# A change to a kernel

A Trainium2 kernel in raw Bass. Each change is traced through the code before it is run; then its result is given, and at the end why.

## The inputs

From the reference program:

~~~python
kernel_name = 'mk_flamingo_gated_d1_seqx_r8_214b67'
~~~

The reference program's inputs, by name, type and shape:

~~~text
x: float32 [32, 64, 256]
ctx_2048: float32 [32, 64, 256]
g_xattn: float32 [1]
g_ffn: float32 [1]
L0_xattn_Wq: float32 [512, 64]
L0_xattn_Wkv: float32 [1024, 64]
L0_xattn_Wout: float32 [64, 512]
L0_xattn_bout: float32 [64]
L0_ffn_gate_w: float32 [8, 256]
L0_ffn_w1: float32 [8, 128, 256]
L0_ffn_w2: float32 [8, 256, 128]
L0_ffn_w3: float32 [8, 128, 256]
L0_ffn_ws1: float32 [128, 256]
L0_ffn_ws2: float32 [256, 128]
L0_ffn_ws3: float32 [128, 256]
~~~

## The kernel

This version passes the check below. Parts that the changes do not touch are left out, as marked.

~~~python
from contextlib import ExitStack
import numpy as np
import concourse.bass as bass
from concourse import mybir
F32 = mybir.dt.float32
F32R = mybir.dt.float32r
ALU = mybir.AluOpType
ACT = mybir.ActivationFunctionType
AX = mybir.AxisListType
P = 128
B, C, N = 32, 64, 256
HEADS, DH = 8, 64
E_ROUTED, INTER = 8, 128
EXPERTS = E_ROUTED + 1
D = N
PAIRS = B // 2
JB = N // P
DB = D // P
EPS = 1e-5
CHUNK = 512
TILES = CHUNK // P
CHUNKS = B * C // CHUNK
W_COLS = EXPERTS * (2 * DB * INTER + D)
W_STEP = W_COLS // B
RING = ["G0", "G1", "U0", "G2", "G3", "S0", "S1", "S2", "S3", "U1", "S4", "S5", "S6", "S7"]
RN = len(RING)
K_ID, K_HEAD, K_PAIR, K_FOLD, K_DEN, K_RANK = 0, 128, 136, 648, 712, 776
K_COLS = 784
def constants():
    k = np.zeros((P, K_COLS), np.float32)
    k[:, K_ID:K_ID + P] = np.eye(P)
    for h in range(HEADS):
        k[C + h, K_HEAD + h] = 1
        row = 32 * (h % 4) + h // 4
        at = K_PAIR + P * (h // 2) + C * (h % 2)
        k[row, at:at + C] = 1
    k[:, K_FOLD:K_FOLD + C] = np.vstack([np.eye(C), np.eye(C)])
    k[:, K_DEN:K_DEN + 32] = 1
    k[:, K_DEN + 1] = 0
    k[:, K_DEN + 32 + 1] = 1
    k[:, K_RANK:K_RANK + E_ROUTED] = E_ROUTED - np.arange(E_ROUTED)
    return k
def need(eng, sem, value):
    if not isinstance(value, int) or value > 0:
        eng.wait_ge(sem, value)
def build(nc, x, ctx_in, g_xattn, g_ffn, wq, wk, wv, woT, bout, gateT, w_all, consts, out):
    with ExitStack() as stack:
        def sb(name, shape, dt=F32):
            return stack.enter_context(nc.sbuf_tensor(name, shape, dt))
        def bank(name):
            return stack.enter_context(nc.psum_tensor(name, [P, 512], F32))
        def sem(name):
            return stack.enter_context(nc.semaphore(name))
        kst = sb("kst", [P, K_COLS])
        ident_r = sb("ident_r", [P, P], F32R)
        pair_r = sb("pair_r", [P, HEADS // 2, P], F32R)
        mhl = sb("mhl", [P, HEADS, P], F32R)
        nhl = sb("nhl", [P, HEADS, C], F32R)
        gates = sb("gates", [P, 2])
        tg = sb("tg", [P, 2])
# ... lines 61 to 70 left out
        x1 = sb("x1", [P, PAIRS, D])
# ... lines 72 to 82 left out
        def attn_sb(name, shape, dt=F32):
            return attention.enter_context(nc.sbuf_tensor(name, shape, dt))
# ... lines 85 to 99 left out
        ex = [attn_sb(f"ex{h}", [P, JB, N]) for h in range(HEADS)]
        wq2, wk2, wv2 = (ex[h].rearrange("p b (k c) -> p (b k) c", c=2 * C).rearrange("p k (r c) -> p k r c", r=2) for h in range(3))
        wo = ex[3][:, 0, :].rearrange("p (k c) -> p k c", c=C)
        os_ = [attn_sb(f"os{q}", [P, HEADS // 2, N]) for q in range(2)]
        rz = attn_sb("rz", [P, N])
        rzh = attn_sb("rzh", [P, N], F32R)
        rzl = attn_sb("rzl", [P, N], F32R)
        acc = attn_sb("acc", [P, N])
        xr = attn_sb("xr", [P, N])
        ps = [bank("ps0"), bank("ps1")]
        pt = [bank("pt0"), bank("pt1")]
        po = [bank("po0"), bank("po1")]
        pz, pm = bank("pz"), bank("pm")
        setup_in = sem("setup_in")
        small_in = sem("small_in")
        w_in = [sem(f"w_in{q}") for q in range(2)]
        consts_done = sem("consts_done")
# ... lines 117 to 141 left out
        mt_done = sem("mt_done")
        st_done = sem("st_done")
        exp_done = sem("exp_done")
        av_done = sem("av_done")
        z_done = sem("z_done")
        os_done = sem("os_done")
        recip_done = sem("recip_done")
        rzh_done = sem("rzh_done")
        rzl_done = sem("rzl_done")
        rb_done = sem("rb_done")
        mul_done = sem("mul_done")
        add_done = sem("add_done")
        sum_done = sem("sum_done")
        y_done = sem("y_done")
        xr_done = sem("xr_done")
        res_done = sem("res_done")
        bnt_done = sem("bnt_done")
# ... lines 159 to 167 left out
        lg_done = sem("lg_done")
# ... lines 169 to 182 left out
        def body_loop(eng, step, finish):
            step(0, 0)
            step(0, 1)
            with eng.Fori(1, PAIRS - 1) as it:
                step(it, 0)
                step(it, 1)
            step(PAIRS - 1, 0)
            step(PAIRS - 1, 1)
            finish()
        def known(v, limit):
            return not isinstance(v, int) or v < limit
        block = attention.enter_context(nc.Block())
        @block.sync
        def _(sp):
            def load(b, q, b_after):
                need(sp, xn_done, b_after)
                for r in (0, C):
                    sp.dma_start(raw_x[q][r:r + C, :], x[bass.ds(b, 1), :, :].rearrange("o c n -> (o c) n")).then_inc(x_in[q], 16)
                need(sp, cl_done, b_after)
                for r in (0, C):
                    sp.dma_start(raw_c[q][r:r + C, :], ctx_in[bass.ds(b, 1), :, :].rearrange("o c n -> (o c) n")).then_inc(c_in[q], 16)
            for t, w in ((wq2, wq), (wk2, wk), (wv2, wv)):
                for r in range(2):
                    sp.dma_start(t[:, :, r, :], w.rearrange("(k p) c -> p k c", p=P)).then_inc(setup_in, 16)
            sp.dma_start(wo[:, :, :], woT.rearrange("(k p) c -> p k c", p=P)).then_inc(setup_in, 16)
            sp.dma_start(kst[:, :], consts).then_inc(setup_in, 16)
            load(0, 0, 0)
            load(1, 1, 0)
            for t, g in enumerate((g_xattn, g_ffn)):
                sp.dma_start(gates[:, t:t + 1], g.rearrange("(a o) -> a o", a=1).broadcast_to([P, 1])).then_inc(small_in, 16)
            for r in (0, C):
                sp.dma_start(bo[r:r + C, :], bout.rearrange("(c o) -> c o", o=1)).then_inc(small_in, 16)
            sp.dma_start(gate_t[:, :, :], gateT.rearrange("(k p) e -> p k e", p=P)).then_inc(small_in, 16)
            def step(it, p):
                s = 2 * it + p
                need(sp, wl_done, s - 1)
                sp.dma_start(w_raw[p][:, :], w_all[:, bass.ds(s * W_STEP, W_STEP)]).then_inc(w_in[p], 16)
                if known(s + 2, B):
                    load(s + 2, p, s + 1)
                if p == 0:
                    need(sp, res_done, 2 * it)
                    sp.dma_start(xr[:, :], x[bass.ds(2 * it, 2), :, :].rearrange("b c n -> (b c) n")).then_inc(xr_in, 16)
            body_loop(sp, step, lambda: None)
        @block.tensor
        def _(pe):
            pe.wait_ge(setup_in, 16 * 8)
            for h in range(HEADS):
                r, k = DH * (h % 2), h // 2
                pe.matmul(ps[h % 2][:, P * k:P * k + P], wk2[r:r + DH, k, :, :].rearrange("d r c -> d (r c)"),
                          wq2[r:r + DH, k, :, :].rearrange("d r c -> d (r c)"), start=True, stop=True)
            for h in range(HEADS):
                r, k = DH * (h % 2), h // 2
                mm = pe.matmul(pt[h % 2][:, C * k:C * k + C], wv2[r:r + DH, k, :, :].rearrange("d r c -> d (r c)"),
                               wo[r:r + DH, k, :], start=True, stop=True)
            mm.then_inc(mprod_done, 1)
            pe.wait_ge(mhl_done, 4)
            pe.wait_ge(consts_done, 3)
# ... lines 240 to 268 left out
            def max_rows(b, free_sem, free_at):
                need(pe, max_done, 8 * b + 8)
                need(pe, free_sem, free_at)
                for ib in range(JB):
                    mm = pe.matmul(pm[:, P * ib:P * ib + P], nmax[:, ib, :], ident_r[:, :], start=True, stop=True)
                mm.then_inc(mt_filled, 1)
            def scores(s, p, h):
                if h == 0:
                    need(pe, xl_done, s + 1)
                    need(pe, mt_done, s + 1)
                    need(pe, gs_done, 4 * s + 4)
                need(pe, exp_done, 8 * s + h - 1)
                for jb in range(JB):
                    js = slice(P * jb, P * jb + P)
                    pe.matmul(pt[h % 2][:, N * jb:N * jb + N], ghl[p][:, h, js], xh[p][:, :], start=True, stop=False)
                    mm = pe.matmul(pt[h % 2][:, N * jb:N * jb + N], ghs[p][:, h, js], xlm[p][:, :], start=False, stop=True)
                mm.then_inc(st_done, 1)
            def weighted(s, p, k):
                need(pe, exp_done, 8 * s + 2 * k + 2)
                need(pe, u_done, 2 * s + 2)
                need(pe, os_done, 4 * s + k - 1)
                for jb in range(JB):
                    for r in range(2):
                        h = 2 * k + r
                        mm = pe.matmul(po[k % 2][C * r:C * r + C, 0:N], u[p][:, jb, h, :], ex[h][:, jb, :],
                                       start=(jb == 0), stop=(jb == JB - 1))
                mm.then_inc(av_done, 1)
            def denominators(s, k):
                if k == 0:
                    need(pe, recip_done, s)
                for jb in range(JB):
                    for t in range(4):
                        mm = pe.matmul(pz[32 * t:32 * t + 32, 0:N], kst[:, K_DEN + 32 * k:K_DEN + 32 * k + 32],
                                       ex[4 * k + t][:, jb, :], start=(k == 0 and jb == 0), stop=(k == 1 and jb == JB - 1))
                mm.then_inc(z_done, 1)
            def spread(f, k):
                if k == 0:
                    need(pe, rzl_done, f + 1)
                    need(pe, mt_done, f + 2 if known(f + 1, B) else B)
                else:
                    need(pe, mul_done, 2 * f + 1)
                for r in range(2):
                    o = pm[:, N * r:N * r + N]
                    pe.matmul(o, pair_r[:, 2 * k + r, :], rzh[:, :], start=True, stop=False)
                    mm = pe.matmul(o, pair_r[:, 2 * k + r, :], rzl[:, :], start=False, stop=True)
                mm.then_inc(rb_done, 1)
            def fold(f, fp):
                need(pe, sum_done, f + 1)
                need(pe, mul_done, 2 * f + 2)
                pe.matmul(pm[C * fp:C * fp + C, 0:N], kst[:, K_FOLD:K_FOLD + C], acc[:, :], start=True, stop=True).then_inc(y_done, 1)
            def turn(pair, f):
                need(pe, xn2_done, pair + 1)
                need(pe, res_done, f + 1)
                for db in range(DB):
                    mm = pe.transpose(pm[:, P * db:P * db + P], xn2[:, P * db:P * db + P], kst[:, K_ID:K_ID + P])
                mm.then_inc(tr_done, 1)
            def route(pair):
                need(pe, xt_done, pair + 1)
                for db in range(DB):
                    mm = pe.matmul(pm[:, 0:E_ROUTED], xt[:, db, :], gate_t[:, db, :], start=(db == 0), stop=(db == DB - 1))
                mm.then_inc(lg_filled, 1)
            for use in RING:
                ring(use, 0, 0)
            max_rows(0, mhl_done, 0)
            def step(it, p):
# ... lines 334 to 338 left out
                def r(*uses):
                    if nxt:
                        for use in uses:
                            ring(use, n, q)
                scores(s, p, 0)
                r("G0")
                scores(s, p, 1)
                r("G1", "U0")
                scores(s, p, 2)
                r("G2")
                if fin:
                    spread(f, 0)
                scores(s, p, 3)
                r("G3")
                weighted(s, p, 0)
                if fin:
                    spread(f, 1)
                r("S0")
                scores(s, p, 4)
                r("S1")
                scores(s, p, 5)
                r("S2")
                weighted(s, p, 1)
                denominators(s, 0)
                r("S3", "U1")
                scores(s, p, 6)
                if fin:
                    fold(f, q)
                r("S4")
                scores(s, p, 7)
                r("S5")
                if tok:
                    turn(it - 1, f)
                weighted(s, p, 2)
                r("S6", "S7")
                if tok:
                    route(it - 1)
                weighted(s, p, 3)
                if nxt:
                    if tok:
                        max_rows(n, lg_done, it)
                    else:
                        max_rows(n, res_done, s)
                denominators(s, 1)
            def finish():
                spread(B - 1, 0)
                spread(B - 1, 1)
                fold(B - 1, 1)
                turn(PAIRS - 1, B - 1)
                route(PAIRS - 1)
            body_loop(pe, step, finish)
        @block.scalar
        def _(act):
            act.wait_ge(mprod_done, 1)
            for r in range(2):
                act.activation(mhl[:, r:HEADS:2, :], ps[r][:, :].rearrange("p (k c) -> p k c", c=P), ACT.Copy).then_inc(mhi_done, 1)
            for r in range(2):
                act.activation(nhl[:, r:HEADS:2, :], pt[r][:, 0:4 * C].rearrange("p (k c) -> p k c", c=C), ACT.Copy).then_inc(mhi_done, 1)
            act.wait_ge(small_in, 16 * 5)
            act.activation(tg[:, :], gates[:, :], ACT.Tanh).then_inc(tanh_done, 1)
            def g_high(b, q, i):
                need(act, ring_filled, RN * b + RING.index(f"G{i}") + 1)
                src = ps[RING.index(f"G{i}") % 2]
                act.activation(ghl[q][:, 2 * i:2 * i + 2, :].rearrange("p h j -> p (h j)"), src[:, :], ACT.Copy).then_inc(gh_done, 1)
                act.activation(ghs[q][0:C, 2 * i:2 * i + 2, :].rearrange("p h j -> p (h j)"), src[0:C, :], ACT.Copy).then_inc(gs_done, 1)
            def u_out(b, q, i):
                need(act, ring_filled, RN * b + RING.index(f"U{i}") + 1)
                act.activation(u[q][:, i, :, :].rearrange("p h c -> p (h c)"), ps[RING.index(f"U{i}") % 2][:, :], ACT.Copy).then_inc(u_done, 1)
            def expo(s, h):
                need(act, st_done, 8 * s + h + 1)
                need(act, z_done, 2 * s - 1 + h // 4)
                act.activation(ex[h][:, :, :].rearrange("p b i -> p (b i)"), pt[h % 2][:, :], ACT.Exp).then_inc(exp_done, 1)
            def sums_out(s, p, k):
                need(act, av_done, 4 * s + k + 1)
                if k == 0:
                    need(act, sum_done, s - 1)
                act.activation(os_[p][:, k, :], po[k % 2][:, 0:N], ACT.Copy).then_inc(os_done, 1)
            def rz_high(f):
                need(act, recip_done, f + 1)
                need(act, rb_done, 2 * f)
                act.activation(rzh[:, :], rz[:, :], ACT.Copy).then_inc(rzh_done, 1)
            def turned(pair):
                need(act, tr_done, pair + 1)
                need(act, lg_filled, pair)
                need(act, xtl_done, pair)
                act.activation(xt[:, :, :].rearrange("p b t -> p (b t)"), pm[:, 0:D], ACT.Copy).then_inc(xt_done, 1)
                need(act, xt_done, pair + 1)
                act.activation(xth[:, :, bass.ds(P * pair, P)], xt[:, :, :], ACT.Copy).then_inc(xth_done, 1)
            for i, use in enumerate(RING):
                if use[0] == "G":
# ... lines 429 to 431 left out
            def step(it, p):
                s, q = 2 * it + p, 1 - p
                n, f = s + 1, s - 1
                nxt = known(n, B)
                fin = not isinstance(s, int) or s > 0
                tok = p == 1 and (not isinstance(it, int) or it > 0)
                expo(s, 0)
                if nxt:
                    g_high(n, q, 0)
                expo(s, 1)
                if nxt:
                    g_high(n, q, 1)
                if fin:
                    rz_high(f)
                if nxt:
                    u_out(n, q, 0)
                expo(s, 2)
                if nxt:
                    g_high(n, q, 2)
                expo(s, 3)
                if nxt:
                    g_high(n, q, 3)
                sums_out(s, p, 0)
                expo(s, 4)
                expo(s, 5)
                sums_out(s, p, 1)
                if nxt:
                    u_out(n, q, 1)
                expo(s, 6)
                expo(s, 7)
                if tok:
                    turned(it - 1)
                sums_out(s, p, 2)
                sums_out(s, p, 3)
            def finish():
                rz_high(B - 1)
                turned(PAIRS - 1)
            body_loop(act, step, finish)
        @block.vector
        def _(dve):
            dve.memset(nmax[:, :, :].bitcast(F32), 0.0).then_inc(zero_done, 1)
            for q in range(2):
                dve.memset(xlm[q][C:P, :].bitcast(F32), 0.0).then_inc(zero_done, 1)
            dve.wait_ge(setup_in, 16 * 8)
            dve.tensor_scalar(ident_r[:, :], kst[:, K_ID:K_ID + P], 1.0, None, ALU.mult).then_inc(consts_done, 1)
            dve.tensor_scalar(pair_r[:, :, :].rearrange("p k m -> p (k m)"), kst[:, K_PAIR:K_PAIR + 4 * P], 1.0, None, ALU.mult).then_inc(consts_done, 1)
            def stats(b, q, i):
                need(dve, x_in[q], 32 * i)
                dve.bn_stats(bn6[q][:, :], raw_x[q][:, :]).then_inc(bn_done, 1)
            def aggregate(b, q):
                dve.bn_aggr(mv[q][:, :], bn6[q][:, :]).then_inc(stats_done, 1)
            def norm(b, q):
                need(dve, rstd_done, b + 1)
                need(dve, st_done, 8 * (b - 1))
                dve.tensor_scalar(xh[q][:, :], raw_x[q][:, :], mv[q][:, 0:1], rstd[q][:, 0:1], ALU.subtract, ALU.mult).then_inc(xh_done, 1)
                need(dve, xl_done, b)
                dve.tensor_scalar(xn[:, :], raw_x[q][0:C, :], mv[q][0:C, 0:1], rstd[q][0:C, 0:1], ALU.subtract, ALU.mult).then_inc(xn_done, 1)
# ... lines 489 to 504 left out
            def g_low(b, q, i):
                need(dve, gh_done, 4 * b + i + 1)
                lo = ghl[q][C:P, 2 * i:2 * i + 2, :].rearrange("p h j -> p (h j)")
                dve.tensor_tensor(lo, ps[RING.index(f"G{i}") % 2][C:P, :], lo.bitcast(F32), ALU.subtract).then_inc(gl_done, 1)
            def maxima(b, h):
                k = RING.index(f"S{h}")
                need(dve, ring_filled, RN * b + k + 1)
                dve.tensor_reduce(nmax[:, :, C + h], ps[k % 2][:, :].rearrange("p (b j) -> p b j", j=N), AX.X, ALU.max, negate=True).then_inc(max_done, 1)
            def max_in(b, q):
                need(dve, mt_filled, b + 1)
                dve.tensor_copy(xlm[q][C:C + HEADS, :], pm[C:C + HEADS, 0:N]).then_inc(mt_done, 1)
            def recip(f):
                need(dve, z_done, 2 * f + 2)
                need(dve, rzl_done, f)
                dve.reciprocal(rz[:, :], pz[:, 0:N]).then_inc(recip_done, 1)
            def divide(f, fp, k):
                need(dve, rb_done, 2 * f + k + 1)
                need(dve, os_done, 4 * f + 2 * k + 2)
                o = os_[fp][:, 2 * k:2 * k + 2, :].rearrange("p k i -> p (k i)")
                dve.tensor_tensor(o, o, pm[:, :], ALU.mult).then_inc(mul_done, 1)
            def residual(f, fp, pair):
                need(dve, y_done, f + 1)
                need(dve, xr_done, pair + 1)
                rows = slice(C * fp, C * fp + C)
                dve.scalar_tensor_tensor(out=x1[rows, pair, :] if isinstance(pair, int) else x1[rows, bass.ds(pair, 1), :].rearrange("p o d -> p (o d)"),
                                         in0=pm[rows, 0:N], scalar=tg[rows, 0:1], in1=xr[rows, :], op0=ALU.mult, op1=ALU.add).then_inc(res_done, 1)
            def x1_of(pair):
                return x1[:, bass.ds(pair, 1), :].rearrange("p o d -> p (o d)")
            def token_stats(pair):
                need(dve, res_done, 2 * pair + 2)
                dve.bn_stats(bn6t[:, :], x1_of(pair)).then_inc(bnt_done, 1)
            def token_aggregate():
                dve.bn_aggr(mvt[:, :], bn6t[:, :]).then_inc(statt_done, 1)
            def token_norm(pair):
                need(dve, rstdt_done, pair + 1)
                need(dve, tr_done, pair)
                dve.tensor_scalar(xn2[:, :], x1_of(pair), mvt[:, 0:1], rstdt[:, 0:1], ALU.subtract, ALU.mult).then_inc(xn2_done, 1)
            def logits_out(pair):
                need(dve, lg_filled, pair + 1)
                dve.tensor_copy(logit[:, bass.ds(pair, 1), :].rearrange("p o e -> p (o e)"), pm[:, 0:E_ROUTED]).then_inc(lg_done, 1)
            def weights_high(s, it, p):
                cols = bass.ds(s * W_STEP, W_STEP)
                need(dve, w_in[p], 16 * (it + 1))
                dve.tensor_scalar(w_hi[:, cols], w_raw[p][:, :], 1.0, None, ALU.mult).then_inc(wh_done, 1)
# ... lines 549 to 554 left out
            def step(it, p):
                s, q = 2 * it + p, 1 - p
                n, f = s + 1, s - 1
                nxt = known(n, B)
                fin = not isinstance(s, int) or s > 0
                late = not isinstance(it, int) or it > 0
                if nxt:
                    norm(n, q)
                if p == 1 and late:
                    token_norm(it - 1)
                if fin:
                    recip(f)
                if nxt:
                    for i in range(3):
                        g_low(n, q, i)
                if fin:
                    divide(f, q, 0)
                if nxt:
                    g_low(n, q, 3)
                if fin:
                    divide(f, q, 1)
                weights_high(s, it, p)
                if nxt:
                    for h in range(4):
                        maxima(n, h)
                if fin:
                    residual(f, q, it if p == 1 else it - 1)
                if p == 0 and late:
                    token_stats(it - 1)
                if known(s + 2, B):
                    stats(s + 2, p, it + 2)
                if nxt:
                    maxima(n, 4)
                if p == 0 and late:
                    need(dve, bnt_done, it)
                if known(s + 2, B):
                    need(dve, bn_done, s + 3)
                if nxt:
                    maxima(n, 5)
                if p == 0 and late:
                    token_aggregate()
                if known(s + 2, B):
                    aggregate(s + 2, p)
                if nxt:
                    for h in range(6, 8):
                        maxima(n, h)
                if p == 1 and late:
                    logits_out(it - 1)
                if nxt:
                    max_in(n, q)
            def finish():
                recip(B - 1)
                divide(B - 1, 1, 0)
                divide(B - 1, 1, 1)
                residual(B - 1, 1, PAIRS - 1)
                token_stats(PAIRS - 1)
                need(dve, bnt_done, PAIRS)
                token_aggregate()
                token_norm(PAIRS - 1)
                logits_out(PAIRS - 1)
            body_loop(dve, step, finish)
        @block.gpsimd
        def _(pool):
# ... lines 618 to 620 left out
            def rstd_of(b, q):
                need(pool, stats_done, b + 1)
                need(pool, xn_done, b - 1)
                pool.tensor_tensor(ve[q][:, :], mv[q][:, 1:2], eps[:, :], ALU.add).then_inc(ve_done, 1)
                need(pool, ve_done, b + 1)
                pool.tensor_tensor(rstd[q][:, :], ve[q][:, :], minus_half[:, :], ALU.pow).then_inc(rstd_done, 1)
            def split_context(b, q, i):
                need(pool, c_in[q], 32 * i)
                need(pool, ring_filled, RN * (b - 2) + RING.index("U1") + 1)
                pool.tensor_tensor(ch[q][:, :], raw_c[q][:, :], zero[:, :].broadcast_to([P, N]), ALU.add).then_inc(ch_done, 1)
                need(pool, ch_done, b + 1)
                pool.tensor_tensor(cl[q][:, :], raw_c[q][:, :], ch[q][:, :].bitcast(F32), ALU.subtract).then_inc(cl_done, 1)
            def x_low(b, q):
                need(pool, xn_done, b + 1)
                need(pool, st_done, 8 * (b - 1))
                pool.tensor_tensor(xlm[q][0:C, :], xn[:, :], xh[q][0:C, :].bitcast(F32), ALU.subtract).then_inc(xl_done, 1)
            pool.wait_ge(zero_done, 6)
            split_context(0, 0, 1)
            rstd_of(0, 0)
            rstd_of(1, 1)
            x_low(0, 0)
            split_context(1, 1, 1)
            pool.wait_ge(tg_done, 1)
            def rz_low(f):
                need(pool, rzh_done, f + 1)
                pool.tensor_tensor(rzl[:, :], rz[:, :], rzh[:, :].bitcast(F32), ALU.subtract).then_inc(rzl_done, 1)
            def add_heads(f, fp):
                need(pool, mul_done, 2 * f + 2)
                o = os_[fp]
                pool.tensor_tensor(o[:, 0:2, :].rearrange("p k i -> p (k i)"), o[:, 0:2, :].rearrange("p k i -> p (k i)"),
                                   o[:, 2:4, :].rearrange("p k i -> p (k i)"), ALU.add).then_inc(add_done, 1)
                need(pool, add_done, f + 1)
                need(pool, y_done, f)
                pool.tensor_tensor(acc[:, :], o[:, 0, :], o[:, 1, :], ALU.add).then_inc(sum_done, 1)
            def weights_low(s, p):
                cols = bass.ds(s * W_STEP, W_STEP)
                need(pool, wh_done, s + 1)
                pool.tensor_tensor(w_lo[:, cols], w_raw[p][:, :], w_hi[:, cols].bitcast(F32), ALU.subtract).then_inc(wl_done, 1)
            def residual_x(it):
                need(pool, xr_in, 16 * (it + 1))
                pool.tensor_tensor(xr[:, :], xr[:, :], tgb[:, :].broadcast_to([P, N]), ALU.add).then_inc(xr_done, 1)
            def token_rstd(pair):
                need(pool, statt_done, pair + 1)
                pool.tensor_tensor(vet[:, :], mvt[:, 1:2], eps[:, :], ALU.add).then_inc(vet_done, 1)
                need(pool, vet_done, pair + 1)
                need(pool, xn2_done, pair)
                pool.tensor_tensor(rstdt[:, :], vet[:, :], minus_half[:, :], ALU.pow).then_inc(rstdt_done, 1)
            def token_low(pair):
                cols = bass.ds(P * pair, P)
                need(pool, xth_done, pair + 1)
                pool.tensor_tensor(xtl[:, :, cols], xt[:, :, :], xth[:, :, cols].bitcast(F32), ALU.subtract).then_inc(xtl_done, 1)
            def step(it, p):
                s, q = 2 * it + p, 1 - p
                n, f = s + 1, s - 1
                fin = not isinstance(s, int) or s > 0
                late = not isinstance(it, int) or it > 0
                if known(n, B):
                    x_low(n, q)
                if p == 1:
                    residual_x(it)
                if fin:
                    rz_low(f)
                    add_heads(f, q)
                weights_low(s, p)
                if known(s + 2, B):
                    split_context(s + 2, p, it + 2)
                if p == 0 and late:
                    token_rstd(it - 1)
                if known(s + 2, B):
                    rstd_of(s + 2, p)
                if p == 1 and late:
                    token_low(it - 1)
            def finish():
                rz_low(B - 1)
                add_heads(B - 1, 1)
                token_rstd(PAIRS - 1)
                token_low(PAIRS - 1)
            body_loop(pool, step, finish)
        attention.close()
        experts = stack.enter_context(ExitStack())
        def ffn_sb(name, shape, dt=F32):
            return experts.enter_context(nc.sbuf_tensor(name, shape, dt))
# ... lines 703 to 708 left out
        hs = [ffn_sb(f"hs{q}", [P, CHUNK]) for q in range(2)]
# ... lines 710 to 712 left out
        UNITS = 2 * EXPERTS
        LAG = 2
# ... lines 715 to 719 left out
        def _(sp):
            o_rows = out.rearrange("b c n -> (b c) n")
            with sp.Fori(0, CHUNKS // 2) as it:
                for half in range(2):
                    sp.wait_ge(y2_done, 2 * (UNITS * it + EXPERTS * (half + 1)))
                    for t in range(TILES):
                        tile = (2 * it + half) * TILES + t
                        sp.dma_start(o_rows[bass.ds(tile * P, P), :], x1[:, bass.ds(tile, 1), :].rearrange("p o d -> p (o d)")).then_inc(out_done, 16)
            sp.wait_ge(out_done, 16 * PAIRS)
# ... lines 729 to 764 left out
        def _(act):
            act.wait_ge(rt_done, 2)
            act.activation(score[:, :, :], left[:, :, :], ACT.Exp).then_inc(rexp_done, 1)
            with act.Fori(0, CHUNKS // 2) as it:
                for j in range(UNITS + 1):
                    if j < UNITS:
                        k = UNITS * it + j
                        act.wait_ge(hu_filled, k + 1)
                        if j >= 2:
                            act.wait_ge(hs_done, k - 1)
                        act.activation(th[j % 2][:, :], ps[j % 2][:, :], ACT.Tanh, scale=0.5).then_inc(th_done, 1)
                    if j >= 1:
                        k, r = UNITS * it + j - 1, (j - 1) % 3
                        act.wait_ge(g_done, k + 1)
                        if j - 1 >= 3:
                            act.wait_ge(y2_filled, 2 * (k - 2))
                        act.activation(gh[r][:, :], g[r][:, :], ACT.Copy).then_inc(ghi_done, 1)
# ... lines 782 to 784 left out
            def small(ins):
                ins.then_inc(rt_done, 1)
                n[0] += 1
                dve.wait_ge(rt_done, n[0])
# ... lines 789 to 833 left out
        def _(pool):
            with pool.Fori(0, CHUNKS // 2) as it:
                for j in range(UNITS):
                    k, r = UNITS * it + j, j % 3
                    pool.wait_ge(ghi_done, k + 1)
                    if j >= 3:
                        pool.wait_ge(y2_filled, 2 * (k - 2))
                    pool.tensor_tensor(gl[r][:, :], g[r][:, :], gh[r][:, :].bitcast(F32), ALU.subtract).then_inc(glo_done, 1)
def kernel(**inputs):
    from concourse import bacc
    from concourse.bass_utils import run_bass_kernel_spmd
    def get(name):
        return np.ascontiguousarray(inputs[name])
# ... lines 847 to 859 left out
    args = [nc.dram_tensor(k, a.shape, mybir.dt.from_np(a.dtype), kind="ExternalInput").ap() for k, a in arrays.items()]
    out = nc.dram_tensor("out", (B, C, N), F32, kind="ExternalOutput").ap()
# ... lines 862 to 865 left out
~~~

## The check

Each version is built for the chip and then run in the instruction-level simulator with its race detector on. The run must end, and the outputs must be finite and agree with the reference within bounds. A version can fail by a data race, a semaphore race, a deadlock, NaN or inf, wrong values, a read of memory that it has not written, or a refusal by the build. The simulator fills memory that was never written with NaN and refuses most reads of bytes that still belong to an earlier tile. The race detector takes semaphore waits and drains, with what follows from them, as order. Queue order serves between TensorE's matmuls and transposes, except in the row-tile case below; on another engine it does not order a compute instruction's write after an earlier compute instruction's read, whatever the distance. It also counts as data races, when nothing orders them, two engines on one PSUM bank and 32-partition quadrant, reads included; two matmuls from different row tiles of one tiling mode into one bank and quadrant; and two Pool instructions in which different Q7 cores both read or both write the same 16 partitions, the cores being counted from each operand's start partition. A wait on an engine's compute instruction covers its earlier compute instructions. Most reads of SBUF or PSUM bytes last written under another tensor's name are refused, padding included.

## Change 1, to the kernel above

~~~diff
--- before.py
+++ after.py
@@ -22,10 +22,11 @@
 CHUNKS = B * C // CHUNK
 W_COLS = EXPERTS * (2 * DB * INTER + D)
 W_STEP = W_COLS // B
-RING = ["G0", "G1", "U0", "G2", "G3", "S0", "S1", "S2", "S3", "U1", "S4", "S5", "S6", "S7"]
+RING = ["G0", "G1", "G2", "S0", "G3", "S1", "S2", "S3", "S4", "S5", "S6", "U0", "S7", "U1"]
 RN = len(RING)
-K_ID, K_HEAD, K_PAIR, K_FOLD, K_DEN, K_RANK = 0, 128, 136, 648, 712, 776
-K_COLS = 784
+K_ID, K_HEAD, K_FOLD, K_DEN, K_RANK, K_LOW, K_PAIR = 0, 128, 136, 200, 264, 272, 273
+K_KEPT = K_PAIR
+K_COLS = K_PAIR + HEADS // 2 * P
 def constants():
     k = np.zeros((P, K_COLS), np.float32)
     k[:, K_ID:K_ID + P] = np.eye(P)
@@ -33,11 +34,14 @@
         k[C + h, K_HEAD + h] = 1
         row = 32 * (h % 4) + h // 4
         at = K_PAIR + P * (h // 2) + C * (h % 2)
-        k[row, at:at + C] = 1
+        k[row, at:at + C] = k[row + 2, at:at + C] = 1
     k[:, K_FOLD:K_FOLD + C] = np.vstack([np.eye(C), np.eye(C)])
     k[:, K_DEN:K_DEN + 32] = 1
-    k[:, K_DEN + 1] = 0
-    k[:, K_DEN + 32 + 1] = 1
+    for row in (1, 3):
+        k[:, K_DEN + row] = 0
+        k[:, K_DEN + 32 + row] = 1
+    for t in range(4):
+        k[32 * t + 2:32 * t + 4, K_LOW] = -1
     k[:, K_RANK:K_RANK + E_ROUTED] = E_ROUTED - np.arange(E_ROUTED)
     return k
 def need(eng, sem, value):
@@ -51,7 +55,7 @@
             return stack.enter_context(nc.psum_tensor(name, [P, 512], F32))
         def sem(name):
             return stack.enter_context(nc.semaphore(name))
-        kst = sb("kst", [P, K_COLS])
+        kst = sb("kst", [P, K_KEPT])
         ident_r = sb("ident_r", [P, P], F32R)
         pair_r = sb("pair_r", [P, HEADS // 2, P], F32R)
         mhl = sb("mhl", [P, HEADS, P], F32R)
@@ -100,11 +104,13 @@
         ex = [attn_sb(f"ex{h}", [P, JB, N]) for h in range(HEADS)]
         wq2, wk2, wv2 = (ex[h].rearrange("p b (k c) -> p (b k) c", c=2 * C).rearrange("p k (r c) -> p k r c", r=2) for h in range(3))
         wo = ex[3][:, 0, :].rearrange("p (k c) -> p k c", c=C)
+        k_pair = ex[4].rearrange("p b i -> p (b i)")
+        ez = [attn_sb(f"ez{t}", [P, N]) for t in range(4)]
         os_ = [attn_sb(f"os{q}", [P, HEADS // 2, N]) for q in range(2)]
         rz = attn_sb("rz", [P, N])
         rzh = attn_sb("rzh", [P, N], F32R)
-        rzl = attn_sb("rzl", [P, N], F32R)
-        acc = attn_sb("acc", [P, N])
+        rzc = attn_sb("rzc", [P, N], F32R)
+        acc = [attn_sb(f"acc{q}", [P, N]) for q in range(2)]
         xr = attn_sb("xr", [P, N])
         ps = [bank("ps0"), bank("ps1")]
         pt = [bank("pt0"), bank("pt1")]
@@ -147,7 +153,8 @@
         os_done = sem("os_done")
         recip_done = sem("recip_done")
         rzh_done = sem("rzh_done")
-        rzl_done = sem("rzl_done")
+        rzc_done = sem("rzc_done")
+        ez_done = sem("ez_done")
         rb_done = sem("rb_done")
         mul_done = sem("mul_done")
         add_done = sem("add_done")
@@ -205,7 +212,8 @@
                 for r in range(2):
                     sp.dma_start(t[:, :, r, :], w.rearrange("(k p) c -> p k c", p=P)).then_inc(setup_in, 16)
             sp.dma_start(wo[:, :, :], woT.rearrange("(k p) c -> p k c", p=P)).then_inc(setup_in, 16)
-            sp.dma_start(kst[:, :], consts).then_inc(setup_in, 16)
+            sp.dma_start(kst[:, :], consts[:, 0:K_KEPT]).then_inc(setup_in, 16)
+            sp.dma_start(k_pair, consts[:, K_PAIR:K_COLS]).then_inc(setup_in, 16)
             load(0, 0, 0)
             load(1, 1, 0)
             for t, g in enumerate((g_xattn, g_ffn)):
@@ -219,13 +227,13 @@
                 sp.dma_start(w_raw[p][:, :], w_all[:, bass.ds(s * W_STEP, W_STEP)]).then_inc(w_in[p], 16)
                 if known(s + 2, B):
                     load(s + 2, p, s + 1)
-                if p == 0:
-                    need(sp, res_done, 2 * it)
+                if p == 1:
+                    need(sp, res_done, it)
                     sp.dma_start(xr[:, :], x[bass.ds(2 * it, 2), :, :].rearrange("b c n -> (b c) n")).then_inc(xr_in, 16)
             body_loop(sp, step, lambda: None)
         @block.tensor
         def _(pe):
-            pe.wait_ge(setup_in, 16 * 8)
+            pe.wait_ge(setup_in, 16 * 9)
             for h in range(HEADS):
                 r, k = DH * (h % 2), h // 2
                 pe.matmul(ps[h % 2][:, P * k:P * k + P], wk2[r:r + DH, k, :, :].rearrange("d r c -> d (r c)"),
@@ -294,31 +302,28 @@
                                        start=(jb == 0), stop=(jb == JB - 1))
                 mm.then_inc(av_done, 1)
             def denominators(s, k):
+                need(pe, ez_done, 8 * s + 4 * k + 4)
                 if k == 0:
                     need(pe, recip_done, s)
-                for jb in range(JB):
-                    for t in range(4):
-                        mm = pe.matmul(pz[32 * t:32 * t + 32, 0:N], kst[:, K_DEN + 32 * k:K_DEN + 32 * k + 32],
-                                       ex[4 * k + t][:, jb, :], start=(k == 0 and jb == 0), stop=(k == 1 and jb == JB - 1))
+                for t in range(4):
+                    mm = pe.matmul(pz[32 * t:32 * t + 32, 0:N], kst[:, K_DEN + 32 * k:K_DEN + 32 * k + 32],
+                                   ez[t][:, :], start=(k == 0), stop=(k == 1))
                 mm.then_inc(z_done, 1)
-            def spread(f, k):
-                if k == 0:
-                    need(pe, rzl_done, f + 1)
-                    need(pe, mt_done, f + 2 if known(f + 1, B) else B)
-                else:
-                    need(pe, mul_done, 2 * f + 1)
+            def spread(f, k, free_sem, free_at):
+                need(pe, rzc_done, f + 1)
+                need(pe, free_sem, free_at)
                 for r in range(2):
-                    o = pm[:, N * r:N * r + N]
-                    pe.matmul(o, pair_r[:, 2 * k + r, :], rzh[:, :], start=True, stop=False)
-                    mm = pe.matmul(o, pair_r[:, 2 * k + r, :], rzl[:, :], start=False, stop=True)
+                    mm = pe.matmul(pm[:, N * r:N * r + N], pair_r[:, 2 * k + r, :], rzc[:, :], start=True, stop=True)
                 mm.then_inc(rb_done, 1)
-            def fold(f, fp):
-                need(pe, sum_done, f + 1)
-                need(pe, mul_done, 2 * f + 2)
-                pe.matmul(pm[C * fp:C * fp + C, 0:N], kst[:, K_FOLD:K_FOLD + C], acc[:, :], start=True, stop=True).then_inc(y_done, 1)
-            def turn(pair, f):
+            def fold(pair, free_sem, free_at):
+                need(pe, sum_done, 2 * pair + 2)
+                need(pe, free_sem, free_at)
+                for r in range(2):
+                    mm = pe.matmul(pm[C * r:C * r + C, 0:N], kst[:, K_FOLD:K_FOLD + C], acc[r][:, :], start=True, stop=True)
+                mm.then_inc(y_done, 1)
+            def turn(pair, free_sem, free_at):
                 need(pe, xn2_done, pair + 1)
-                need(pe, res_done, f + 1)
+                need(pe, free_sem, free_at)
                 for db in range(DB):
                     mm = pe.transpose(pm[:, P * db:P * db + P], xn2[:, P * db:P * db + P], kst[:, K_ID:K_ID + P])
                 mm.then_inc(tr_done, 1)
@@ -340,51 +345,57 @@
                     if nxt:
                         for use in uses:
                             ring(use, n, q)
+                if fin:
+                    weighted(f, q, 2)
                 scores(s, p, 0)
                 r("G0")
                 scores(s, p, 1)
-                r("G1", "U0")
+                r("G1")
+                if fin:
+                    weighted(f, q, 3)
+                if tok:
+                    fold(it - 1, mt_done, s + 1)
                 scores(s, p, 2)
                 r("G2")
                 if fin:
-                    spread(f, 0)
+                    denominators(f, 1)
                 scores(s, p, 3)
-                r("G3")
+                r("S0", "G3")
                 weighted(s, p, 0)
-                if fin:
-                    spread(f, 1)
-                r("S0")
+                r("S1")
                 scores(s, p, 4)
-                r("S1")
+                r("S2")
                 scores(s, p, 5)
-                r("S2")
+                r("S3")
+                if fin:
+                    spread(f, 0, *((res_done, it) if tok else (mt_done, s + 1)))
+                r("S4")
                 weighted(s, p, 1)
+                if fin:
+                    spread(f, 1, mul_done, 2 * f + 1)
                 denominators(s, 0)
-                r("S3", "U1")
                 scores(s, p, 6)
-                if fin:
-                    fold(f, q)
-                r("S4")
+                r("S5")
                 scores(s, p, 7)
-                r("S5")
-                if tok:
-                    turn(it - 1, f)
-                weighted(s, p, 2)
-                r("S6", "S7")
+                r("S6", "U0")
+                if tok:
+                    turn(it - 1, mul_done, 2 * f + 2)
+                r("S7", "U1")
                 if tok:
                     route(it - 1)
-                weighted(s, p, 3)
                 if nxt:
                     if tok:
                         max_rows(n, lg_done, it)
                     else:
-                        max_rows(n, res_done, s)
-                denominators(s, 1)
+                        max_rows(n, mul_done, 2 * f + 2)
             def finish():
-                spread(B - 1, 0)
-                spread(B - 1, 1)
-                fold(B - 1, 1)
-                turn(PAIRS - 1, B - 1)
+                weighted(B - 1, 1, 2)
+                weighted(B - 1, 1, 3)
+                denominators(B - 1, 1)
+                spread(B - 1, 0, lg_done, PAIRS - 1)
+                spread(B - 1, 1, mul_done, 2 * B - 1)
+                fold(PAIRS - 1, mul_done, 2 * B)
+                turn(PAIRS - 1, res_done, PAIRS)
                 route(PAIRS - 1)
             body_loop(pe, step, finish)
         @block.scalar
@@ -406,7 +417,8 @@
                 act.activation(u[q][:, i, :, :].rearrange("p h c -> p (h c)"), ps[RING.index(f"U{i}") % 2][:, :], ACT.Copy).then_inc(u_done, 1)
             def expo(s, h):
                 need(act, st_done, 8 * s + h + 1)
-                need(act, z_done, 2 * s - 1 + h // 4)
+                need(act, av_done, 4 * (s - 1) + h // 2 + 1)
+                need(act, ez_done, 8 * (s - 1) + h + 1)
                 act.activation(ex[h][:, :, :].rearrange("p b i -> p (b i)"), pt[h % 2][:, :], ACT.Exp).then_inc(exp_done, 1)
             def sums_out(s, p, k):
                 need(act, av_done, 4 * s + k + 1)
@@ -415,7 +427,7 @@
                 act.activation(os_[p][:, k, :], po[k % 2][:, 0:N], ACT.Copy).then_inc(os_done, 1)
             def rz_high(f):
                 need(act, recip_done, f + 1)
-                need(act, rb_done, 2 * f)
+                need(act, rzc_done, f)
                 act.activation(rzh[:, :], rz[:, :], ACT.Copy).then_inc(rzh_done, 1)
             def turned(pair):
                 need(act, tr_done, pair + 1)
@@ -435,35 +447,38 @@
                 nxt = known(n, B)
                 fin = not isinstance(s, int) or s > 0
                 tok = p == 1 and (not isinstance(it, int) or it > 0)
+                def g_(i):
+                    if nxt:
+                        g_high(n, q, i)
+                if fin:
+                    sums_out(f, q, 2)
                 expo(s, 0)
-                if nxt:
-                    g_high(n, q, 0)
+                g_(0)
                 expo(s, 1)
-                if nxt:
-                    g_high(n, q, 1)
+                g_(1)
+                if fin:
+                    sums_out(f, q, 3)
+                expo(s, 2)
+                g_(2)
+                expo(s, 3)
+                g_(3)
                 if fin:
                     rz_high(f)
-                if nxt:
-                    u_out(n, q, 0)
-                expo(s, 2)
-                if nxt:
-                    g_high(n, q, 2)
-                expo(s, 3)
-                if nxt:
-                    g_high(n, q, 3)
                 sums_out(s, p, 0)
                 expo(s, 4)
                 expo(s, 5)
                 sums_out(s, p, 1)
+                expo(s, 6)
+                expo(s, 7)
+                if nxt:
+                    u_out(n, q, 0)
+                if tok:
+                    turned(it - 1)
                 if nxt:
                     u_out(n, q, 1)
-                expo(s, 6)
-                expo(s, 7)
-                if tok:
-                    turned(it - 1)
-                sums_out(s, p, 2)
-                sums_out(s, p, 3)
             def finish():
+                sums_out(B - 1, 1, 2)
+                sums_out(B - 1, 1, 3)
                 rz_high(B - 1)
                 turned(PAIRS - 1)
             body_loop(act, step, finish)
@@ -472,9 +487,9 @@
             dve.memset(nmax[:, :, :].bitcast(F32), 0.0).then_inc(zero_done, 1)
             for q in range(2):
                 dve.memset(xlm[q][C:P, :].bitcast(F32), 0.0).then_inc(zero_done, 1)
-            dve.wait_ge(setup_in, 16 * 8)
+            dve.wait_ge(setup_in, 16 * 9)
             dve.tensor_scalar(ident_r[:, :], kst[:, K_ID:K_ID + P], 1.0, None, ALU.mult).then_inc(consts_done, 1)
-            dve.tensor_scalar(pair_r[:, :, :].rearrange("p k m -> p (k m)"), kst[:, K_PAIR:K_PAIR + 4 * P], 1.0, None, ALU.mult).then_inc(consts_done, 1)
+            dve.tensor_scalar(pair_r[:, :, :].rearrange("p k m -> p (k m)"), k_pair, 1.0, None, ALU.mult).then_inc(consts_done, 1)
             def stats(b, q, i):
                 need(dve, x_in[q], 32 * i)
                 dve.bn_stats(bn6[q][:, :], raw_x[q][:, :]).then_inc(bn_done, 1)
@@ -515,23 +530,26 @@
                 dve.tensor_copy(xlm[q][C:C + HEADS, :], pm[C:C + HEADS, 0:N]).then_inc(mt_done, 1)
             def recip(f):
                 need(dve, z_done, 2 * f + 2)
-                need(dve, rzl_done, f)
+                need(dve, rzc_done, f)
                 dve.reciprocal(rz[:, :], pz[:, 0:N]).then_inc(recip_done, 1)
+            def rz_split(f):
+                need(dve, rzh_done, f + 1)
+                need(dve, rb_done, 2 * f)
+                dve.scalar_tensor_tensor(out=rzc[:, :], in0=rzh[:, :].bitcast(F32), scalar=kst[:, K_LOW:K_LOW + 1], in1=rz[:, :],
+                                         op0=ALU.mult, op1=ALU.add).then_inc(rzc_done, 1)
             def divide(f, fp, k):
                 need(dve, rb_done, 2 * f + k + 1)
                 need(dve, os_done, 4 * f + 2 * k + 2)
                 o = os_[fp][:, 2 * k:2 * k + 2, :].rearrange("p k i -> p (k i)")
                 dve.tensor_tensor(o, o, pm[:, :], ALU.mult).then_inc(mul_done, 1)
-            def residual(f, fp, pair):
-                need(dve, y_done, f + 1)
+            def residual(pair):
+                need(dve, y_done, pair + 1)
                 need(dve, xr_done, pair + 1)
-                rows = slice(C * fp, C * fp + C)
-                dve.scalar_tensor_tensor(out=x1[rows, pair, :] if isinstance(pair, int) else x1[rows, bass.ds(pair, 1), :].rearrange("p o d -> p (o d)"),
-                                         in0=pm[rows, 0:N], scalar=tg[rows, 0:1], in1=xr[rows, :], op0=ALU.mult, op1=ALU.add).then_inc(res_done, 1)
+                dve.scalar_tensor_tensor(out=x1_of(pair), in0=pm[:, 0:N], scalar=tg[:, 0:1], in1=xr[:, :],
+                                         op0=ALU.mult, op1=ALU.add).then_inc(res_done, 1)
             def x1_of(pair):
                 return x1[:, bass.ds(pair, 1), :].rearrange("p o d -> p (o d)")
             def token_stats(pair):
-                need(dve, res_done, 2 * pair + 2)
                 dve.bn_stats(bn6t[:, :], x1_of(pair)).then_inc(bnt_done, 1)
             def token_aggregate():
                 dve.bn_aggr(mvt[:, :], bn6t[:, :]).then_inc(statt_done, 1)
@@ -558,55 +576,62 @@
                 nxt = known(n, B)
                 fin = not isinstance(s, int) or s > 0
                 late = not isinstance(it, int) or it > 0
+                tok = p == 1 and late
+                def m(*hs):
+                    if nxt:
+                        for h in hs:
+                            maxima(n, h)
                 if nxt:
                     norm(n, q)
-                if p == 1 and late:
-                    token_norm(it - 1)
+                    g_low(n, q, 0)
+                    g_low(n, q, 1)
+                if tok:
+                    residual(it - 1)
+                    need(dve, res_done, it)
+                if nxt:
+                    g_low(n, q, 2)
+                if tok:
+                    token_stats(it - 1)
+                    need(dve, bnt_done, it)
+                m(0)
+                if tok:
+                    token_aggregate()
                 if fin:
                     recip(f)
                 if nxt:
-                    for i in range(3):
-                        g_low(n, q, i)
-                if fin:
-                    divide(f, q, 0)
-                if nxt:
                     g_low(n, q, 3)
-                if fin:
-                    divide(f, q, 1)
+                m(1)
+                if fin:
+                    rz_split(f)
                 weights_high(s, it, p)
-                if nxt:
-                    for h in range(4):
-                        maxima(n, h)
-                if fin:
-                    residual(f, q, it if p == 1 else it - 1)
-                if p == 0 and late:
-                    token_stats(it - 1)
+                m(2)
                 if known(s + 2, B):
                     stats(s + 2, p, it + 2)
-                if nxt:
-                    maxima(n, 4)
-                if p == 0 and late:
-                    need(dve, bnt_done, it)
+                m(3)
+                if fin:
+                    divide(f, q, 0)
                 if known(s + 2, B):
                     need(dve, bn_done, s + 3)
-                if nxt:
-                    maxima(n, 5)
-                if p == 0 and late:
-                    token_aggregate()
+                m(4)
                 if known(s + 2, B):
                     aggregate(s + 2, p)
-                if nxt:
-                    for h in range(6, 8):
-                        maxima(n, h)
-                if p == 1 and late:
+                if fin:
+                    divide(f, q, 1)
+                if tok:
+                    token_norm(it - 1)
+                m(5)
+                m(6, 7)
+                if tok:
                     logits_out(it - 1)
                 if nxt:
                     max_in(n, q)
             def finish():
                 recip(B - 1)
+                rz_split(B - 1)
                 divide(B - 1, 1, 0)
                 divide(B - 1, 1, 1)
-                residual(B - 1, 1, PAIRS - 1)
+                residual(PAIRS - 1)
+                need(dve, res_done, PAIRS)
                 token_stats(PAIRS - 1)
                 need(dve, bnt_done, PAIRS)
                 token_aggregate()
@@ -641,17 +666,19 @@
             x_low(0, 0)
             split_context(1, 1, 1)
             pool.wait_ge(tg_done, 1)
-            def rz_low(f):
-                need(pool, rzh_done, f + 1)
-                pool.tensor_tensor(rzl[:, :], rz[:, :], rzh[:, :].bitcast(F32), ALU.subtract).then_inc(rzl_done, 1)
-            def add_heads(f, fp):
+            def add_keys(s, h):
+                need(pool, exp_done, 8 * s + h + 1)
+                if h % 4 == 0:
+                    need(pool, z_done, 2 * s + h // 4)
+                pool.tensor_tensor(ez[h % 4][:, :], ex[h][:, 0, :], ex[h][:, 1, :], ALU.add).then_inc(ez_done, 1)
+            def add_heads(f, fp, folded):
                 need(pool, mul_done, 2 * f + 2)
                 o = os_[fp]
                 pool.tensor_tensor(o[:, 0:2, :].rearrange("p k i -> p (k i)"), o[:, 0:2, :].rearrange("p k i -> p (k i)"),
                                    o[:, 2:4, :].rearrange("p k i -> p (k i)"), ALU.add).then_inc(add_done, 1)
                 need(pool, add_done, f + 1)
-                need(pool, y_done, f)
-                pool.tensor_tensor(acc[:, :], o[:, 0, :], o[:, 1, :], ALU.add).then_inc(sum_done, 1)
+                need(pool, y_done, folded)
+                pool.tensor_tensor(acc[fp][:, :], o[:, 0, :], o[:, 1, :], ALU.add).then_inc(sum_done, 1)
             def weights_low(s, p):
                 cols = bass.ds(s * W_STEP, W_STEP)
                 need(pool, wh_done, s + 1)
@@ -674,25 +701,36 @@
                 n, f = s + 1, s - 1
                 fin = not isinstance(s, int) or s > 0
                 late = not isinstance(it, int) or it > 0
+                tok = p == 1 and late
+                if fin:
+                    for h in range(6, 8):
+                        add_keys(f, h)
                 if known(n, B):
                     x_low(n, q)
-                if p == 1:
-                    residual_x(it)
-                if fin:
-                    rz_low(f)
-                    add_heads(f, q)
-                weights_low(s, p)
+                add_keys(s, 0)
+                if p == 0 and late:
+                    residual_x(it - 1)
+                add_keys(s, 1)
                 if known(s + 2, B):
                     split_context(s + 2, p, it + 2)
-                if p == 0 and late:
+                if tok:
                     token_rstd(it - 1)
+                add_keys(s, 2)
+                weights_low(s, p)
+                add_keys(s, 3)
+                if fin:
+                    add_heads(f, q, it if p == 1 else it - 1)
                 if known(s + 2, B):
                     rstd_of(s + 2, p)
-                if p == 1 and late:
+                for h in range(4, 6):
+                    add_keys(s, h)
+                if tok:
                     token_low(it - 1)
             def finish():
-                rz_low(B - 1)
-                add_heads(B - 1, 1)
+                for h in range(6, 8):
+                    add_keys(B - 1, h)
+                residual_x(PAIRS - 1)
+                add_heads(B - 1, 1, PAIRS - 1)
                 token_rstd(PAIRS - 1)
                 token_low(PAIRS - 1)
             body_loop(pool, step, finish)
~~~

### Trace

1. Hunks in order.
 - RING is reordered; constants are re-laid, with K_LOW added, K_PAIR last, and kst cut to 273 columns.
 - ex[4] is aliased as k_pair (512 columns). New ez[0..3]; rzl becomes rzc; acc becomes two buffers. New semaphores rzc_done and ez_done.
 - sp: nine setup DMAs, and the xr load moves to p == 1.
 - PE: denominators read ez; spread uses one matmul per r; fold goes per pair; weighted 2, 3 and denominators 1 move to the next step.
 - ACT: expo waits on av_done and ez_done; sums_out 2, 3 move.
 - DVE: rz_split is new, residual goes per pair, and the order changes.
 - Pool: add_keys is new, rz_low is dropped, residual_x moves.

2. Ring parity. Old positions: G0=0, G1=1, U0=2, G2=3, G3=4. New: G0=0, G1=1, G2=2, S0=3, G3=4, S1=5, S2=6, S3=7, S4=8, S5=9, S6=10, U0=11, S7=12, U1=13. Banks are `k % 2`, and readers use RING.index, so they follow. The function `ring` is left out, so its release waits (how position k-2 is awaited) are unseen. Does PE issue in that order? Calls run G0; G1; G2; S0,G3; S1; S2; S3; S4; S5; S6,U0; S7,U1. This equals RING.

3. Is split_context's wait still right? `need(pool, ring_filled, RN * (b - 2) + RING.index("U1") + 1)` becomes 14(b-2)+14. U0 and U1 are both at or before it, so ch and cl of b-2 are free.

4. Constants. Rows 32t+0..3 of pz: K_DEN column m feeds output row m of each 32. For k=0, columns 1 and 3 are zero; for k=1, only 1 and 3 are one. So rows 0, 2, 4.. hold the head-t sum and rows 1, 3 the head-(4+t) sum. `row = 32 * (h % 4) + h // 4`, and row+2 holds the same head's sum. K_LOW is -1 on rows 32t+2 and 32t+3, so rzc = rz - rzh there and rz rounded elsewhere. pair_r has ones on row and row+2, so the result is hi + lo. On rows with K_LOW 0, 0*rzh + rz is written to F32R, which rounds like rzh. The k=1 slice is columns 232 to 264, inside 273, and does not reach K_RANK. In it, columns other than 1 and 3 are zero, as required.

5. PSUM start flags for denominators: each t writes quadrant 32t with `start=(k == 0)`, then k=1 adds. Each quadrant has its own zero region. In the old code the k=0, jb=1 matmul had no start either. The second group now runs in the next step; pz has no other writer shown. recip_done of s is awaited at k=0: denominators(s,0) needs recip(s-1), which needs z_done 2s, from denominators(s-1,1) earlier in step s. This is satisfiable.

6. Setup. k_pair lies in ex[4], DMA'd in; DVE reads it for pair_r. The first write of ex[4] is expo(0,4), behind st_done, hence scores, hence the PE wait `consts_done, 3`, which covers pair_r. setup_in totals 6+1+1+1 = 9, times 16. Is kst's DMA source `consts[:, 0:K_KEPT]` legal? It has contiguous rows. wq2 in ex[0..2] is read by early PE work, before scores, as before. Any Pool or other wait on setup_in in left-out lines (618 to 620) is unseen, as is the use of kst there. K_HEAD still lies in kst.

7. expo: `av_done, 4*(s-1) + h//2 + 1` and `ez_done, 8*(s-1)+h+1`. For s=0, h=0..7 the values are at most 0 (h=7: -4+3+1=0; -8+8=0). With s=1, h=6 it needs av 4 and ez 7. weighted(0,3) comes in step 1 after scores(1,1); ez 7 is add_keys(0,6), at the top of step 1 of Pool. Good. ex rewritten after both readers, so PE and Pool are ordered.

8. add_keys: exp_done order is 8s+h+1. At h%4==0, z_done 2s+h//4. For h=0: z_done 2s means denominators(s-1,1) done, so ez is free. For h=4: 2s+1 means denominators(s,0). Heads 1..3 follow that wait on Pool. All operands span 128 partitions in SBUF. Pool add_keys(s,4) waits denominators(s,0), which needs ez 8s+4, already issued.

9. Deadlock walk, step s on PE: weighted(f,2) needs exp 8f+6 and os_done 4f+1. weighted(f,3) needs os 4f+2; sums_out(f,1) precedes. scores(s,1) comes before weighted(f,3), and needs exp 8s, all of f. ACT: sums_out(f,2), expo(s,0), which needs ez 8f+1 and av 4f+1; g_0, expo(s,1), g_1, sums_out(f,3), expo(s,2), g_2, expo(s,3). PE scores(s,2) needs expo(s,0); fine. denominators(f,1) needs ez 8f+8, from Pool's step start. Pool x_low(n) needs xn from DVE norm(n), which needs st_done 8s; those scores occurred in step f. Fine.

10. DVE: g_low 0, 1; residual(it-1) when tok needs y_done and xr_done; fold needs sum_done 2*pair+2 = 2it, i.e. add_heads(2it-1), done in Pool's step 2it. Step 2it+1 has f=2it. Good. mt_done s+1 = max_in(s), done at the end of DVE's step s-1. xr_done: residual_x(it-1) is in Pool's step 2it, after xr_in 16*it, loaded at sp step 2it-1 with `res_done, it`.

11. Check that load: at sp step (it, p=1), xr for pair it overwrites pair it-1, awaiting res_done it, produced in DVE step 2it+1. The sp load(s+2) for s=2it+1 precedes it. DVE step 2it+2 needs residual_x(it) only later. At it=0 the wait is zero. Can sp block DVE in the same step? Its w_raw load is issued before. Fine.

12. recip(f) in DVE after g_low 2, m(0): needs z 2f+2, from PE denominators(f,1), after G2, before S0. m(0) is before recip and waits ring S0, which sits after scores(s,3); that needs exp 8s+2, from ACT after g_high 1 and sums_out 3. S0 on bank 1 needs G1 released; fine. G3 needs G2 released: g_low 2 precedes. rz_split needs rzh; ACT rz_high follows g_(3), filled by G3 right after S0. S1 reuses bank 1, after m(0). PE reaches weighted(s,0) with exp 8s+2. Fine.

13. spread(f,0) on PE after S3 needs rzc f+1 and, if tok, res_done it; DVE passed both. S3 on bank 1 needs S1 read, m(1), before rz_split. S4 on bank 0 needs S2, m(2), after weights_high. divide(f,0) follows m(3); S3 is issued before spread. m(4) after it: S4. S5 (bank 1) needs m(3). spread(f,1) needs mul 2f+1. divide(f,1) needs os 4f+4: sums_out(f,3). S6 needs m(4); S6, U0 before turn: U0 on bank 1 needs m(5), after token_norm. token_norm needs rstdt from token_rstd, Pool after split_context(s+2).

14. Does that split_context stall?ring_filled 14s+14 is U1 of sample s, issued in step s-1, so no stall. statt_done comes early on DVE, after residual. So turn, route, logits_out and max_rows complete in order. `ring`'s release waits and the prologues are left out (kernel partly left out), so they stay open.

15. pm as one bank, middle tok step s=2it+1: max_in(s), then fold (mt_done s+1), residual, spread 0 (res_done it), divide 0, spread 1 (mul 2f+1), divide 1, turn (mul 2f+2), turned, route (xt_done), logits_out, max_rows (lg_done it). Each writer awaits the last reader. For p=0: spread 0 (mt_done s+1), spread 1, max_rows (mul 2f+2). finish: lg_done 15, mul 63, mul 64, res 16. Fold's two matmuls use different column tiles in disjoint quadrants; the Trainium skill's PSUM page lets column tiles share a bank.

16. Is u overwritten too early? u_out(n) writes u[q], read by weighted(f,2) and weighted(f,3) now in the same step. ACT's sums_out(f,3) waited av_done 4f+4 earlier. Closed. os_[p] reuse: sums_out(s,0) waits sum_done s-1, covering add_heads(s-2).

17. acc: p=1, f=2it, acc[0], last read by fold(it-1): `folded` = it. p=0, f=2it-1, acc[1]: it-1. Finish: 15. Right, and PE fold(it-1) needs only earlier sums.

18. Same-engine hazards. rzc: rb_done 2f. rz: rzc_done f covers rz_high also. rzh: rzc_done f. token_stats after residual: `need(dve, res_done, it)`; aggregate: bnt_done. mvt rewritten after token_norm's read: logits_out's wait on lg_filled follows from xn2_done through turn. rz_split's own rz is ordered via rzh_done.

19. Legality: rz_split has all operands from partition 0, in SBUF; residual has one PSUM input. `x1_of(pair)` with an int pair was already used by token_stats. Space: kst -2044, ez +4096, acc +1024, net 3076 B per partition; the total cannot be formed.

20. Forecast: no fault appears. The riskiest access is ex[h] rewritten while Pool and PE read it across a step boundary, closed by `need(act, av_done, 4 * (s - 1) + h // 2 + 1)` with the ez_done wait. Doubt remains only over the unseen `ring` waits and space. The version is expected to pass.

Verdict before the run: it passes the check (chance of passing: 82 in 100).

### Result

The version passed the check.

## Why change 1 passed

A near version deadlocked:

~~~text
DeadlockException: Deadlock detected!
simulate(): machine quiescent with 41 timeline(s) still parked — deadlock:
  core 0 I-1403: parked on SemWait { wait: SyncWait { sync_type: semaphore, id: 133, ant_name: Some("st_done"), wait_mode: sem_ge_imm, wait_value: Some(7), wait_reg: None }, receive_overhead_ns: 8 }
  core 0 I-1933: parked on SemWait { wait: SyncWait { sync_type: semaphore, id: 125, ant_name: Some("ring_filled"), wait_mode: sem_ge_imm, wait_value: Some(24), wait_reg: None }, receive_overhead_ns: 7 }
[cut]
~~~

From that version to this one:

~~~diff
--- before.py
+++ after.py
@@ -551,5 +551,4 @@
                 return x1[:, bass.ds(pair, 1), :].rearrange("p o d -> p (o d)")
             def token_stats(pair):
-                need(dve, res_done, pair + 1)
                 dve.bn_stats(bn6t[:, :], x1_of(pair)).then_inc(bnt_done, 1)
             def token_aggregate():
@@ -589,8 +588,9 @@
                 if tok:
                     residual(it - 1)
-                    token_stats(it - 1)
+                    need(dve, res_done, it)
                 if nxt:
                     g_low(n, q, 2)
                 if tok:
+                    token_stats(it - 1)
                     need(dve, bnt_done, it)
                 m(0)
@@ -604,4 +604,5 @@
                 if fin:
                     rz_split(f)
+                weights_high(s, it, p)
                 m(2)
                 if known(s + 2, B):
@@ -620,5 +621,4 @@
                     token_norm(it - 1)
                 m(5)
-                weights_high(s, it, p)
                 m(6, 7)
                 if tok:
@@ -632,4 +632,5 @@
                 divide(B - 1, 1, 1)
                 residual(PAIRS - 1)
+                need(dve, res_done, PAIRS)
                 token_stats(PAIRS - 1)
                 need(dve, bnt_done, PAIRS)
~~~

The tightest place is Pool's order in `step`: `weights_low(s, p)` stands before `add_keys(s, 3)`, so the new key sums also wait on DVE's `weights_high`. The chain runs:
- `denominators(s, 0)` needs `ez_done` at 8s + 4, which is `add_keys(s, 3)`.
- `weights_low` needs `wh_done` at s + 1.
- On PE, `denominators(s, 0)` stands before `scores(s, p, 6)` and `r("S5")`.

The passing version puts `weights_high(s, it, p)` right after `rz_split`, before `m(2)`. No ring use that PE issues after `denominators(s, 0)` stands ahead of `wh_done` on DVE, so this cycle cannot close.

The near version put it after `m(5)`. Its message gives `ring_filled` at 24 = 14·1 + 9 + 1, which is S5 of sample 1, so likely DVE in `maxima(1, 5)`. It also gives `st_done` at 7 = `expo(0, 6)`, likely ACT, waiting for `scores(0, 0, 6)`. The message names neither the PE nor the Pool wait (the rest is cut). The code closes the cycle: DVE waits for S5, PE holds S5 behind `ez_done` 4, Pool holds that behind `wh_done` 1, and DVE holds that behind `m(5)`. The rule comes from the code: each engine issues in order and stops at its wait. At s = 0 the token branches are off, so they are not the cause.

On a chip. No chip run of this version is shown, and a pass in the simulator leaves that open.

The trace in hindsight. The forecast was right, but the link on which the near version hung was never traced. Steps 8, 9, 12 and 13 walk the queues without joining `weights_low`, `wh_done` and `add_keys(s, 3)`; step 8 only says "already issued".

Step 10 is false in "loaded at sp step 2it-1 with `res_done, it`": pair it-1 is loaded there with value it-1.

Step 12 is false in "from ACT after g_high 1 and sums_out 3": exp 8s+2 is `expo(s, 1)`, issued before both.

Steps 2, 12, 13 and 14 rest on the left-out release waits of `ring`. The pass settles for the simulated run the doubts over these, over the prologues and over space.

To carry over. When a new wait is hung on an engine's queue (here `ez_done` on Pool), trace every instruction queued ahead of its increment, unrelated work such as `weights_low` included, back to the engine that feeds it and check that this engine is not itself waiting for the consumer.
